# Patch-embedding, Mamba and mixture-of-experts tower in raw Bass: new ordering of softplus reads on two engines, and one load semaphore per expert-weight slot

A Trainium2 kernel in raw Bass, reviewed for correctness before it was run.

## The reference

~~~python
import numpy as np
import jax
import jax.numpy as jnp
def _softmax(x, axis=-1):
    return jax.nn.softmax(x, axis=axis)
def _gelu(x):
    return jax.nn.gelu(x, approximate=True)
def _silu(x):
    return jax.nn.silu(x)
def _sigmoid(x):
    return jax.nn.sigmoid(x)
def _layernorm(x, axis=-1, eps=1e-05):
    m = jnp.mean(x, axis=axis, keepdims=True)
    v = jnp.var(x, axis=axis, keepdims=True)
    return (x - m) / jnp.sqrt(v + eps)
def _scatter_add(tgt, idx, src, axis=0):
    return tgt.at[idx].add(src)
def _segment_sum(src, seg, n):
    return jax.ops.segment_sum(src, seg, n)
kernel_name = 'mk_vit_tower_postln_d1_tok_img768_r4_59afe6'
def setup_inputs(seed: int=0):
    np.random.seed(seed)
    _w = jnp.asarray
    def _rec_inputs():
        import jax
        import jax.numpy as jnp
        _rk = jax.random.key(seed)
        x = -0.000222058 + 0.999998 * jax.random.normal(jax.random.fold_in(_rk, 1), (4, 3, 128, 128), jnp.float32)
        return x
    x = _rec_inputs()
    def _L0_tok_setup():
        import jax, jax.numpy as jnp
        import numpy as np
        key = jax.random.key(seed)
        kx, kw, kb = jax.random.split(key, 3)
        B, C, H, Wd = (32, 3, 128, 128)
        P, E = (16, 192)
        x = jax.random.normal(kx, (B, C, H, Wd), dtype=jnp.float32)
        W = jax.random.normal(kw, (P * P, E), dtype=jnp.float32) * 0.02
        b = jax.random.normal(kb, (E,), dtype=jnp.float32) * 0.02
        return {'x': x, 'W': W, 'b': b}
    _L0_tok_all = _L0_tok_setup()
    _L0_tok_in = {k: v for k, v in _L0_tok_all.items() if k in ('W', 'b')}
    del _L0_tok_all
    def _L0_attn_setup():
        import jax, jax.numpy as jnp
        import numpy as np
        D_MODEL = 192
        EXPAND = 2
        D_INNER = EXPAND * D_MODEL
        D_STATE = 64
        D_CONV = 4
        DT_RANK = (D_MODEL + 15) // 16
        BATCH = 8
        SEQ = 1024
        LN_EPS = 1e-05
        def _mamba_block(x, ln_w, ln_b, in_proj_w, conv_w, conv_b, x_proj_w, dt_proj_w, dt_proj_b, A_log, D, out_proj_w):
            mu = jnp.mean(x, axis=-1, keepdims=True)
            var = jnp.mean(jnp.square(x - mu), axis=-1, keepdims=True)
            xn = (x - mu) * jax.lax.rsqrt(var + LN_EPS) * ln_w + ln_b
            xz = jnp.einsum('bld,ed->ble', xn, in_proj_w)
            xc, z = jnp.split(xz, 2, axis=-1)
            xt = jnp.transpose(xc, (0, 2, 1))
            xconv = jax.lax.conv_general_dilated(xt, conv_w, window_strides=(1,), padding=[(D_CONV - 1, 0)], dimension_numbers=('NCH', 'OIH', 'NCH'), feature_group_count=D_INNER)
            xs = jax.nn.silu(jnp.transpose(xconv, (0, 2, 1)) + conv_b)
            dbl = jnp.einsum('bld,ed->ble', xs, x_proj_w)
            dtp, Bm, Cm = jnp.split(dbl, [DT_RANK, DT_RANK + D_STATE], axis=-1)
            dt = jax.nn.softplus(jnp.einsum('blr,dr->bld', dtp, dt_proj_w) + dt_proj_b)
            A = -jnp.exp(A_log)
            def step(h, inp):
                dt_t, B_t, C_t, x_t = inp
                dA = jnp.exp(dt_t[:, :, None] * A)
                h = dA * h + dt_t[:, :, None] * B_t[:, None, :] * x_t[:, :, None]
                y_t = jnp.einsum('bdn,bn->bd', h, C_t)
                return (h, y_t)
            h0 = jnp.zeros((x.shape[0], D_INNER, D_STATE), xs.dtype)
            seq_in = (jnp.transpose(dt, (1, 0, 2)), jnp.transpose(Bm, (1, 0, 2)), jnp.transpose(Cm, (1, 0, 2)), jnp.transpose(xs, (1, 0, 2)))
            _, ys = jax.lax.scan(step, h0, seq_in)
            y = jnp.transpose(ys, (1, 0, 2)) + xs * D
            y = y * jax.nn.silu(z)
            out = jnp.einsum('bld,ed->ble', y, out_proj_w)
            return x + out
        key = jax.random.key(seed)
        ks = jax.random.split(key, 8)
        s = 0.02
        x = jax.random.normal(ks[0], (BATCH, SEQ, D_MODEL), jnp.float32)
        ln_w = jnp.ones((D_MODEL,), jnp.float32)
        ln_b = jnp.zeros((D_MODEL,), jnp.float32)
        in_proj_w = jax.random.normal(ks[1], (2 * D_INNER, D_MODEL), jnp.float32) * s
        conv_w = jax.random.normal(ks[2], (D_INNER, 1, D_CONV), jnp.float32) * 0.1
        conv_b = jnp.zeros((D_INNER,), jnp.float32)
        x_proj_w = jax.random.normal(ks[3], (DT_RANK + 2 * D_STATE, D_INNER), jnp.float32) * s
        dt_proj_w = jax.random.normal(ks[4], (D_INNER, DT_RANK), jnp.float32) * DT_RANK ** (-0.5)
        dt_init = jax.random.uniform(ks[5], (D_INNER,), jnp.float32) * (0.1 - 0.001) + 0.001
        dt_proj_b = jnp.log(jnp.expm1(dt_init))
        A_log = jnp.log(jnp.broadcast_to(jnp.arange(1, D_STATE + 1, dtype=jnp.float32), (D_INNER, D_STATE)))
        D = jnp.ones((D_INNER,), jnp.float32)
        out_proj_w = jax.random.normal(ks[6], (D_MODEL, D_INNER), jnp.float32) * s
        return {'x': x, 'ln_w': ln_w, 'ln_b': ln_b, 'in_proj_w': in_proj_w, 'conv_w': conv_w, 'conv_b': conv_b, 'x_proj_w': x_proj_w, 'dt_proj_w': dt_proj_w, 'dt_proj_b': dt_proj_b, 'A_log': A_log, 'D': D, 'out_proj_w': out_proj_w}
    _L0_attn_all = _L0_attn_setup()
    _L0_attn_in = {k: v for k, v in _L0_attn_all.items() if k in ('ln_w', 'ln_b', 'in_proj_w', 'conv_w', 'conv_b', 'x_proj_w', 'dt_proj_w', 'dt_proj_b', 'A_log', 'D', 'out_proj_w')}
    del _L0_attn_all
    def _L0_ffn_setup():
        import jax, jax.numpy as jnp
        import numpy as np
        from jax import lax
        B, T, H = (2, 256, 192)
        E = 64
        I = 64
        TOP_K = 8
        key = jax.random.key(seed)
        k0, k1, k2, k3, k4 = jax.random.split(key, 5)
        hidden_states = jax.random.normal(k0, (B, T, H), dtype=jnp.float32)
        router_w = jax.random.normal(k1, (E, H), dtype=jnp.float32) * 0.02
        w_gate = jax.random.normal(k2, (E, H, I), dtype=jnp.float32) * 0.02
        w_up = jax.random.normal(k3, (E, H, I), dtype=jnp.float32) * 0.02
        w_down = jax.random.normal(k4, (E, I, H), dtype=jnp.float32) * 0.02
        return {'hidden_states': hidden_states, 'router_w': router_w, 'w_gate': w_gate, 'w_up': w_up, 'w_down': w_down}
    _L0_ffn_all = _L0_ffn_setup()
    _L0_ffn_in = {k: v for k, v in _L0_ffn_all.items() if k in ('router_w', 'w_gate', 'w_up', 'w_down')}
    del _L0_ffn_all
    return {'x': x, 'L0_tok_W': _L0_tok_in['W'], 'L0_tok_b': _L0_tok_in['b'], 'L0_attn_ln_w': _L0_attn_in['ln_w'], 'L0_attn_ln_b': _L0_attn_in['ln_b'], 'L0_attn_in_proj_w': _L0_attn_in['in_proj_w'], 'L0_attn_conv_w': _L0_attn_in['conv_w'], 'L0_attn_conv_b': _L0_attn_in['conv_b'], 'L0_attn_x_proj_w': _L0_attn_in['x_proj_w'], 'L0_attn_dt_proj_w': _L0_attn_in['dt_proj_w'], 'L0_attn_dt_proj_b': _L0_attn_in['dt_proj_b'], 'L0_attn_A_log': _L0_attn_in['A_log'], 'L0_attn_D': _L0_attn_in['D'], 'L0_attn_out_proj_w': _L0_attn_in['out_proj_w'], 'L0_ffn_router_w': _L0_ffn_in['router_w'], 'L0_ffn_w_gate': _L0_ffn_in['w_gate'], 'L0_ffn_w_up': _L0_ffn_in['w_up'], 'L0_ffn_w_down': _L0_ffn_in['w_down']}
def reference(x, L0_tok_W, L0_tok_b, L0_attn_ln_w, L0_attn_ln_b, L0_attn_in_proj_w, L0_attn_conv_w, L0_attn_conv_b, L0_attn_x_proj_w, L0_attn_dt_proj_w, L0_attn_dt_proj_b, L0_attn_A_log, L0_attn_D, L0_attn_out_proj_w, L0_ffn_router_w, L0_ffn_w_gate, L0_ffn_w_up, L0_ffn_w_down):
    import jax
    import jax.numpy as jnp
    def _L0_tok_ref(x, W, b):
        import jax, jax.numpy as jnp
        import numpy as np
        B, C, H, Wd = x.shape
        P = int(np.sqrt(W.shape[0]))
        Hp, Wp = (H // P, Wd // P)
        patches = x.reshape(B, C, Hp, P, Wp, P).transpose(0, 1, 2, 4, 3, 5)
        patches = patches.reshape(B, C * Hp * Wp, P * P)
        return jnp.einsum('bnp,pe->bne', patches, W) + b
    def _L0_attn_ref(x, ln_w, ln_b, in_proj_w, conv_w, conv_b, x_proj_w, dt_proj_w, dt_proj_b, A_log, D, out_proj_w):
        import jax, jax.numpy as jnp
        import numpy as np
        D_MODEL = 192
        EXPAND = 2
        D_INNER = EXPAND * D_MODEL
        D_STATE = 64
        D_CONV = 4
        DT_RANK = (D_MODEL + 15) // 16
        BATCH = 8
        SEQ = 1024
        LN_EPS = 1e-05
        def _mamba_block(x, ln_w, ln_b, in_proj_w, conv_w, conv_b, x_proj_w, dt_proj_w, dt_proj_b, A_log, D, out_proj_w):
            mu = jnp.mean(x, axis=-1, keepdims=True)
            var = jnp.mean(jnp.square(x - mu), axis=-1, keepdims=True)
            xn = (x - mu) * jax.lax.rsqrt(var + LN_EPS) * ln_w + ln_b
            xz = jnp.einsum('bld,ed->ble', xn, in_proj_w)
            xc, z = jnp.split(xz, 2, axis=-1)
            xt = jnp.transpose(xc, (0, 2, 1))
            xconv = jax.lax.conv_general_dilated(xt, conv_w, window_strides=(1,), padding=[(D_CONV - 1, 0)], dimension_numbers=('NCH', 'OIH', 'NCH'), feature_group_count=D_INNER)
            xs = jax.nn.silu(jnp.transpose(xconv, (0, 2, 1)) + conv_b)
            dbl = jnp.einsum('bld,ed->ble', xs, x_proj_w)
            dtp, Bm, Cm = jnp.split(dbl, [DT_RANK, DT_RANK + D_STATE], axis=-1)
            dt = jax.nn.softplus(jnp.einsum('blr,dr->bld', dtp, dt_proj_w) + dt_proj_b)
            A = -jnp.exp(A_log)
            def step(h, inp):
                dt_t, B_t, C_t, x_t = inp
                dA = jnp.exp(dt_t[:, :, None] * A)
                h = dA * h + dt_t[:, :, None] * B_t[:, None, :] * x_t[:, :, None]
                y_t = jnp.einsum('bdn,bn->bd', h, C_t)
                return (h, y_t)
            h0 = jnp.zeros((x.shape[0], D_INNER, D_STATE), xs.dtype)
            seq_in = (jnp.transpose(dt, (1, 0, 2)), jnp.transpose(Bm, (1, 0, 2)), jnp.transpose(Cm, (1, 0, 2)), jnp.transpose(xs, (1, 0, 2)))
            _, ys = jax.lax.scan(step, h0, seq_in)
            y = jnp.transpose(ys, (1, 0, 2)) + xs * D
            y = y * jax.nn.silu(z)
            out = jnp.einsum('bld,ed->ble', y, out_proj_w)
            return x + out
        return _mamba_block(x, ln_w, ln_b, in_proj_w, conv_w, conv_b, x_proj_w, dt_proj_w, dt_proj_b, A_log, D, out_proj_w)
    def _L0_ffn_ref(hidden_states, router_w, w_gate, w_up, w_down):
        import jax, jax.numpy as jnp
        import numpy as np
        from jax import lax
        B, T, H = (2, 256, 192)
        E = 64
        I = 64
        TOP_K = 8
        b, t, h = hidden_states.shape
        x = hidden_states.reshape(-1, h)
        n = x.shape[0]
        logits = x @ router_w.T
        probs = jax.nn.softmax(logits.astype(jnp.float32), axis=-1)
        top_w, top_i = lax.top_k(probs, TOP_K)
        top_w = top_w / jnp.sum(top_w, axis=-1, keepdims=True)
        top_w = top_w.astype(x.dtype)
        rw = jnp.zeros((n, E), dtype=x.dtype).at[jnp.arange(n)[:, None], top_i].set(top_w)
        def step(acc, inp):
            wg, wu, wd, w = inp
            hmid = jax.nn.silu(x @ wg) * (x @ wu)
            return (acc + w[:, None] * (hmid @ wd), None)
        out, _ = lax.scan(step, jnp.zeros_like(x), (w_gate, w_up, w_down, rw.T))
        return out.reshape(b, t, h)
    h = _L0_tok_ref(x, L0_tok_W, L0_tok_b)
    h = _layernorm(h + _L0_attn_ref(h, L0_attn_ln_w, L0_attn_ln_b, L0_attn_in_proj_w, L0_attn_conv_w, L0_attn_conv_b, L0_attn_x_proj_w, L0_attn_dt_proj_w, L0_attn_dt_proj_b, L0_attn_A_log, L0_attn_D, L0_attn_out_proj_w), axis=-1)
    h = _layernorm(h + _L0_ffn_ref(h, L0_ffn_router_w, L0_ffn_w_gate, L0_ffn_w_up, L0_ffn_w_down), axis=-1)
    return h
_drawn_inputs = setup_inputs
def setup_inputs(seed=0):
    import zlib
    import numpy as np
    out = dict(_drawn_inputs(seed))
    spreads = {'L0_attn_ln_w': (1.0, 0.6),
     'L0_attn_ln_b': (0.0, 0.8),
     'L0_attn_conv_b': (0.0, 0.8),
     'L0_attn_D': (1.0, 0.6)}
    factors = {'L0_attn_in_proj_w': 8.0,
     'L0_attn_conv_w': 8.0,
     'L0_attn_x_proj_w': 8.0,
     'L0_attn_dt_proj_w': 8.0,
     'L0_attn_dt_proj_b': 8.0,
     'L0_attn_A_log': 8.0,
     'L0_attn_out_proj_w': 8.0,
     'L0_ffn_router_w': 8.0,
     'L0_ffn_w_gate': 8.0,
     'L0_ffn_w_up': 8.0,
     'L0_ffn_w_down': 8.0}
    for name, (base, spread) in spreads.items():
        noise = np.random.default_rng([zlib.crc32(name.encode()), seed]).standard_normal(out[name].shape)
        drawn = base * np.exp(spread * noise) if base else spread * noise
        out[name] = jnp.asarray(drawn.astype(out[name].dtype))
    for name, factor in factors.items():
        out[name] = (out[name] * factor).astype(out[name].dtype)
    return out
~~~

## The kernel before

This version failed with a data race:

~~~text
PsumBankConflict: PSUM bank conflict (core 0): DVE READ(pD) and the earlier Activation READ(pD) both use PSUM bank 0, partitions 0-31, and nothing orders them: the earlier instruction is Activation instruction #14 and engine DVE is only synchronized with Activation instructions through #12. Two engines may not access one 2048-byte PSUM bank within the same 32-partition quadrant at the same time, reads included and whether or not their bytes overlap (here partitions 0-127 on Activation and 0-127 on DVE): the bank is one single-ported RAM per partition and the hardware does not arbitrate. On trn2 the NEFF runs to completion and NRT reports TRAINIUM_NC_ERROR_TYPE_PSUM_COLLISION (NRT_EXEC_COMPLETED_WITH_ERR, code 1004), a colliding read can return corrupted data and a colliding Activation or DVE write is mostly dropped; measured for every pairing of a PE write, an Activation read or write and a DVE read or write in one block, clean across quadrants and across banks. Order the two with a semaphore wait, or put them on different banks. (neuron-cc's scheduler fences such pairs, in a pass concourse does not run; Tile serializes the accesses to each PSUM bank.)
Prior Instruction I-1026 : ACT Activation out=[dt.float32@vabs_set+192:[[576, 128], [1, 192]]] in=[dt.float32@pD_set+192:[[1024, 128], [1, 192]], dt.float32@dtb_set+1:[[3, 128], [1, 1]], 1, 0] func=ActivationFunctionType.Abs  update:S[vabs_ready]++1
[cut]
~~~

~~~python
from contextlib import ExitStack
import concourse.bass as bass
from concourse import mybir
F32 = mybir.dt.float32
BF16 = mybir.dt.bfloat16
ALU = mybir.AluOpType
ACT = mybir.ActivationFunctionType
NB = 4
T = 192
TT = 96
E = 192
EK = 96
NC = 3
N = 64
R = 12
CONV = 4
PAIRS = 32
HALF = 32
ROUNDS = 16
SUB = 6
EPS = 1e-5
def log1p_coefficients():
    import numpy as np
    deg = 11
    x = 0.5 + 0.5 * np.cos(np.pi * (np.arange(deg + 1) + 0.5) / (deg + 1))
    y = np.log1p(x) / x
    cheb = np.polynomial.Chebyshev.fit(x, y, deg, domain=[0, 1])
    return [float(c) for c in cheb.convert(kind=np.polynomial.Polynomial).coef]
def vit_mamba_moe(nc, x, tok_w, tok_b, ln_w, ln_b, in_w, conv_w, conv_b, xp_w, dtp_w, dtp_b, a_log, d_skip, out_w,
                  router_w, wgu, wd, ident, eye3, out):
    with ExitStack() as ctx:
        def sb(name, shape, dt=F32):
            return ctx.enter_context(nc.sbuf_tensor(name, shape, dt))
        def bank(name, dt=F32):
            return ctx.enter_context(nc.psum_tensor(name, [128, 512], dt))
        def sem(name):
            return ctx.enter_context(nc.semaphore(name))
        tokw = sb("tokw", [128, 2, E])
        tokb = sb("tokb", [1, E])
        ones = sb("ones", [1, TT])
        lnw = sb("lnw", [EK, 2])
        lnb = sb("lnb", [EK, 2])
        inw = sb("inw", [EK, 2, 2 * NC * 128])
        convw = sb("convw", [128, NC, CONV])
        convb = sb("convb", [128, NC])
        xpw = sb("xpw", [128, NC, R + 4 * 96])
        dtw = sb("dtw", [R, NC * 128])
        dtb = sb("dtb", [128, NC])
        alog = sb("alog", [128, NC, N])
        aneg = sb("aneg", [128, NC, N])
        dsk = sb("dsk", [128, NC])
        outw = sb("outw", [128, NC, E])
        rw_w = sb("rw_w", [EK, 2, 64])
        idn = sb("idn", [128, 128])
        eye = sb("eye", [96, HALF])
        sel_state = sb("sel_state", [96, HALF, 128], BF16)
        sel_expert = sb("sel_expert", [96, HALF, 64], BF16)
        zero_w = sb("zero_w", [1, 128], BF16)
        zero_x = sb("zero_x", [1, 2 * T], BF16)
        xb = sb("xb", [128, 2, T])
        h = sb("h", [TT, 2, E])
        stats = sb("stats", [TT, 2, 6])
        mv = sb("mv", [TT, 2, 2])
        var = sb("var", [TT, 2])
        root = sb("root", [TT, 2])
        newton = sb("newton", [TT, 2])
        rstd = sb("rstd", [TT, 2])
        hn = sb("hn", [TT, 2, E])
        hnT = sb("hnT", [EK, 2, T])
        xpad = sb("xpad", [128, NC, CONV - 1 + T])
        zth = sb("zth", [128, NC, T])
        gate = sb("gate", [128, NC, T])
        cacc = sb("cacc", [128, NC, T])
        cth = sb("cth", [128, NC, T])
        xs = sb("xs", [128, NC, T])
        dtr = sb("dtr", [R, T])
        vabs = sb("vabs", [128, NC, T])
        vexp = sb("vexp", [128, NC, T])
        vmax = sb("vmax", [128, NC, T])
        poly = sb("poly", [128, NC, T])
        dt = sb("dt", [128, NC, T])
        u = sb("u", [128, NC, T])
        bc_split = sb("bc_split", [96, 2, 2, T], BF16)
        bc_rest = sb("bc_rest", [96, 2, 2, T])
        yt = sb("yt", [128, NC, T])
        yg = sb("yg", [128, NC, T])
        res = sb("res", [TT, 2, E])
        h1 = sb("h1", [TT, 2, E])
        h1T = sb("h1T", [EK, 2, T])
        logit = sb("logit", [TT, 2, 64])
        top8 = sb("top8", [TT, 2, 8])
        nmax = sb("nmax", [TT, 2])
        lrest = sb("lrest", [TT, 2, 64])
        lexp = sb("lexp", [TT, 2, 64])
        lmask = sb("lmask", [TT, 2, 64])
        wsum = sb("wsum", [TT, 2])
        winv = sb("winv", [TT, 2])
        wrep = sb("wrep", [TT, 2, 2, 3, HALF])
        rw_split = sb("rw_split", [96, 2, T], BF16)
        rw_rest = sb("rw_rest", [96, 2, T])
        ores = sb("ores", [TT, 2, E])
        outb = sb("outb", [TT, 2, E])
        da = sb("da", [128, SUB, 2, T])
        hs = sb("hs", [128, SUB, 2, T])
        hc = sb("hc", [128, SUB, 2, T])
        cbc = sb("cbc", [128, 2, 2, T])
        gu_w = sb("gu_w", [EK, 2, 2, 2, 128])
        dn_w = sb("dn_w", [128, 2, E])
        rwb = sb("rwb", [128, 2, T])
        gth = sb("gth", [128, 2, T])
        hm1 = sb("hm1", [128, 2, T])
        hm2 = sb("hm2", [128, 2, T])
        hm = sb("hm", [128, 2, T])
        pD = ctx.enter_context(nc.psum_tensor("pD", [128, 2, 512], F32))
        pB = bank("pB")
        pC = bank("pC")
        pY = ctx.enter_context(nc.psum_tensor("pY", [128, 2, 512], F32))
        pG = bank("pG")
        pM = bank("pM")
        def y_of(c):
            return pY[:, c // 2, (c % 2) * T:(c % 2) * T + T]
        def pair(ap, w=T):
            return ap[:, 0:2 * w].rearrange("p (a t) -> p a t", a=2)
        names = """w_in x_in zeros_set ones_set pad_set da_reset a_exp a_ready sel_ready embed_done h_copied hn_ready hnT_done
            hnT_ready in_done xc_copied z_tanh gate_ready z_copied conv_ready conv_tanh xs_ready xp_done dtr_ready bc_ready dtp_done
            vabs_ready vexp_ready vmax_ready u_ready y_zeroed b_filled c_filled c_copied dbx_done da_ready scan_done
            hc_done y_added y_taken yg_ready op_done h1_ready h1T_done h1T_ready rt_done logit_ready nmax_ready lexp_ready
            wrep_ready wT_done rw_ready m_zeroed gu_loaded dn_loaded gu_done dn_done rw_filled rw_copied g_tanh hm2_done
            hm_ready out_ready stored settled var_front root_front var_tail root_tail var_finish root_finish front_v tail_v hm1_done finish_v""".split()
        s = {n: sem(n) for n in names}
        WEIGHTS = [(tokw, tok_w), (tokb, tok_b), (idn, ident), (eye, eye3), (lnw, ln_w), (lnb, ln_b), (inw, in_w),
                   (convw, conv_w), (convb, conv_b), (xpw, xp_w), (dtw, dtp_w), (dtb, dtp_b), (alog, a_log),
                   (dsk, d_skip), (outw, out_w), (rw_w, router_w)]
        W_ALL = 16 * len(WEIGHTS)
        out_v = out.rearrange("b (t p) e -> p (b t) e", t=2)
        DBX0, SCAN0, HC0, YA0, CC0, RC0, GU0, DN0, HM20, HM0 = 3, SUB, SUB, SUB, 1, 1, 2, 2, 1, 2
        block = ctx.enter_context(nc.Block())
        @block.sync
        def _(sp):
            sp.dma_start(xb[:, :, :], x[0]).then_inc(s["x_in"], 16)
            for dst, src in WEIGHTS:
                sp.dma_start(dst[tuple(slice(None) for _ in dst.shape)], src).then_inc(s["w_in"], 16)
            def load_x(b):
                sp.wait_ge(s["embed_done"], b)
                sp.dma_start(xb[:, :, :].rearrange("p k t -> p (k t)"),
                             x.rearrange("b p k t -> p b (k t)")[:, bass.ds(b, 1), :]).then_inc(s["x_in"], 16)
            def load_experts(b):
                with sp.Fori(0, ROUNDS) as i:
                    for j in range(2):
                        sp.wait_ge(s["gu_done"], b * PAIRS + i * 2 + (j + 1))
                        sp.dma_start(gu_w[:, j].rearrange("p k g c -> p (k g c)"),
                                     wgu[:, bass.ds(i * 2 + j, 1), :]).then_inc(s["gu_loaded"], 16)
                        sp.wait_ge(s["dn_done"], b * PAIRS + i * 2 + (j + 1))
                        sp.dma_start(dn_w[:, j, :], wd[:, bass.ds(i * 2 + j, 1), :]).then_inc(s["dn_loaded"], 16)
            def store(b):
                sp.wait_ge(s["out_ready"], b * 2 + 2)
                sp.dma_start(out_v[:, bass.ds(b * 2, 2), :], outb[:, :, :]).then_inc(s["stored"], 16)
            load_experts(0)
            load_x(1)
            store(0)
            with sp.Fori(1, NB - 1) as b:
                load_experts(b)
                load_x(b + 1)
                store(b)
            load_experts(NB - 1)
            store(NB - 1)
            sp.wait_ge(s["stored"], 16 * NB)
        @block.tensor
        def _(pe):
            def front(b):
                pe.wait_ge(s["x_in"], b * 16 + 16)
                if not isinstance(b, int):
                    pe.wait_ge(s["h1_ready"], b)
                for t in range(2):
                    o = pD[0:TT, 0, t * E:(t + 1) * E]
                    for k in range(2):
                        pe.matmul(o, xb[:, k, t * TT:(t + 1) * TT], tokw[:, k, :], start=(k == 0), stop=False)
                    mm = pe.matmul(o, ones[0:1, :], tokb[0:1, :], start=False, stop=True)
                mm.then_inc(s["embed_done"], 1)
                pe.wait_ge(s["hn_ready"], b * 2 + 2)
                if not isinstance(b, int):
                    pe.wait_ge(s["h1T_ready"], b)
                for k in range(2):
                    for t in range(2):
                        mm = pe.transpose(pD[0:EK, 1, k * T + t * TT:k * T + (t + 1) * TT],
                                          hn[:, t, k * EK:(k + 1) * EK], idn[0:TT, 0:TT])
                mm.then_inc(s["hnT_done"], 1)
                pe.wait_ge(s["hnT_ready"], b * 2 + 2)
                if not isinstance(b, int):
                    pe.wait_ge(s["rw_ready"], b)
                    pe.wait_ge(s["rw_copied"], RC0 + b * ROUNDS)
                for m in range(6):
                    o = [pB, pC, pD[:, 0, :]][m // 2][:, (m % 2) * T:(m % 2) * T + T]
                    for k in range(2):
                        mm = pe.matmul(o, inw[:, k, m * 128:(m + 1) * 128], hnT[:, k, :], start=(k == 0), stop=(k == 1))
                    if m % 2:
                        mm.then_inc(s["in_done"], 1)
                pe.wait_ge(s["xs_ready"], b + 1)
                pe.wait_ge(s["xc_copied"], b * 3 + 3)
                pe.wait_ge(s["gate_ready"], b * 3 + 3)
                pe.wait_ge(s["z_tanh"], b * 2 + 2)
                for c in range(NC):
                    mm = pe.matmul(pD[0:R, 1, 0:T], xpw[:, c, 0:R], xs[:, c, :], start=(c == 0), stop=(c == 2))
                mm.then_inc(s["xp_done"], 1)
                for q in range(4):
                    o = [pB, pC][q // 2][0:96, (q % 2) * T:(q % 2) * T + T]
                    for c in range(NC):
                        mm = pe.matmul(o, xpw[:, c, R + q * 96:R + (q + 1) * 96], xs[:, c, :],
                                       start=(c == 0), stop=(c == 2))
                    if q % 2:
                        mm.then_inc(s["xp_done"], 1)
                pe.wait_ge(s["dtr_ready"], b + 1)
                for c in range(NC):
                    o = pD[:, c // 2, (c % 2) * T:(c % 2) * T + T]
                    mm = pe.matmul(o, dtw[:, c * 128:(c + 1) * 128], dtr[:, :], start=True, stop=True)
                mm.then_inc(s["dtp_done"], 1)
            def zero_y(b):
                if not isinstance(b, int):
                    pe.wait_ge(s["y_taken"], b * 3)
                for k in range(2):
                    mm = pe.matmul(pY[:, k, 0:2 * T], zero_w[:, :], zero_x[:, :], start=True, stop=True)
            def fill(b, i, j):
                k = b * PAIRS + i * 2 + j
                for which, bank_, filled in ((0, pB, "b_filled"), (1, pC, "c_filled")):
                    if which == 0:
                        pe.wait_ge(s["dbx_done"], DBX0 + k * 3)
                    else:
                        pe.wait_ge(s["c_copied"], CC0 + k)
                    for e in range(2):
                        n = i * 4 + j * 2 + e
                        mm = pe.matmul(bank_[:, e * T:(e + 1) * T], sel_state[:, bass.ds(n % HALF, 1), :].rearrange("p a m -> p (a m)"),
                                       bc_split[:, which, bass.ds(n // HALF, 1), :].rearrange("p a t -> p (a t)"), start=True, stop=True)
                    mm.then_inc(s[filled], 1)
            def add_y(b, i, j):
                for c in range(NC):
                    v = b * (ROUNDS * SUB) + i * SUB + (j * 3 + c)
                    pe.wait_ge(s["hc_done"], HC0 + 1 + v)
                    for e in range(2):
                        mm = pe.matmul(y_of(c), idn[:, :], hc[:, j * 3 + c, e, :], start=False, stop=False,
                                       skip_group_check=True)
                    mm.then_inc(s["y_added"], 1)
            def scan(b):
                zero_y(b)
                pe.wait_ge(s["bc_ready"], b * 2 + 2)
                for j in range(2):
                    fill(b, 0, j)
                with pe.Fori(0, ROUNDS - 1) as i:
                    for j in range(2):
                        fill(b, i + 1, j)
                        add_y(b, i, j)
                for j in range(2):
                    add_y(b, ROUNDS - 1, j)
            def tail(b):
                pe.wait_ge(s["yg_ready"], b + 1)
                for t in range(2):
                    for c in range(NC):
                        mm = pe.matmul(pD[0:TT, 0, t * E:(t + 1) * E], yg[:, c, t * TT:(t + 1) * TT], outw[:, c, :],
                                       start=(c == 0), stop=(c == 2))
                mm.then_inc(s["op_done"], 1)
                pe.wait_ge(s["h1_ready"], b + 1)
                for k in range(2):
                    for t in range(2):
                        mm = pe.transpose(pD[0:EK, 1, k * T + t * TT:k * T + (t + 1) * TT],
                                          h1[:, t, k * EK:(k + 1) * EK], idn[0:TT, 0:TT])
                mm.then_inc(s["h1T_done"], 1)
                pe.wait_ge(s["h1T_ready"], b + 1)
                for t in range(2):
                    for k in range(2):
                        mm = pe.matmul(pB[0:TT, t * 64:(t + 1) * 64], h1T[:, k, t * TT:(t + 1) * TT], rw_w[:, k, :],
                                       start=(k == 0), stop=(k == 1))
                mm.then_inc(s["rt_done"], 1)
                pe.wait_ge(s["wrep_ready"], b * 2 + 2)
                for hf in range(2):
                    for t in range(2):
                        mm = pe.transpose(pC[0:96, hf * T + t * TT:hf * T + (t + 1) * TT],
                                          wrep[:, t, hf].rearrange("p s e -> p (s e)"), idn[0:TT, 0:TT])
                mm.then_inc(s["wT_done"], 1)
            def zero_moe(b):
                if not isinstance(b, int):
                    pe.wait_ge(s["out_ready"], b * 2)
                pe.matmul(pM[0:TT, 0:2 * E], zero_w[:, 0:TT], zero_x[:, :], start=True, stop=True)
            def expert_weights(b, i):
                pe.wait_ge(s["rw_ready"], b + 1)
                pe.wait_ge(s["rw_copied"], RC0 + b * ROUNDS + i)
                for j in range(2):
                    ex = i * 4 + j * 2
                    mm = pe.matmul(pC[:, j * T:(j + 1) * T],
                                   sel_expert[:, bass.ds(ex % HALF, 2), :].rearrange("p a m -> p (a m)"),
                                   rw_split[:, bass.ds(ex // HALF, 1), :].rearrange("p a t -> p (a t)"),
                                   start=True, stop=True)
                mm.then_inc(s["rw_filled"], 1)
            def gate_up(b, i, j):
                k = b * PAIRS + i * 2 + j
                pe.wait_ge(s["gu_loaded"], k * 16 + 16)
                pe.wait_ge(s["hm2_done"], HM20 + k)
                for g in range(2):
                    for c in range(2):
                        mm = pe.matmul(pG[:, g * 256:g * 256 + T], gu_w[:, j, c, g, :], h1T[:, c, :],
                                       start=(c == 0), stop=(c == 1))
                mm.then_inc(s["gu_done"], 1)
            def down(b, i, j):
                k = b * PAIRS + i * 2 + j
                pe.wait_ge(s["dn_loaded"], k * 16 + 16)
                pe.wait_ge(s["hm_ready"], HM0 + 1 + k)
                for t in range(2):
                    mm = pe.matmul(pM[0:TT, t * E:(t + 1) * E], hm[:, j, t * TT:(t + 1) * TT], dn_w[:, j, :],
                                   start=False, stop=False, skip_group_check=True)
                mm.then_inc(s["dn_done"], 1)
            def moe(b):
                zero_moe(b)
                with pe.Fori(0, ROUNDS) as i:
                    expert_weights(b, i)
                    gate_up(b, i, 0)
                    gate_up(b, i, 1)
                    down(b, i, 0)
                    down(b, i, 1)
            pe.wait_ge(s["w_in"], W_ALL)
            pe.wait_ge(s["ones_set"], 1)
            pe.wait_ge(s["zeros_set"], 1)
            pe.wait_ge(s["sel_ready"], 1)
            def image(b):
                front(b)
                scan(b)
                tail(b)
                moe(b)
            image(0)
            with pe.Fori(1, NB) as b:
                image(b)
        @block.scalar
        def _(act):
            def norm_root(kind, b):
                act.wait_ge(s["var_" + kind], b + 1)
                act.activation(root[:, :], var[:, :], ACT.Sqrt).then_inc(s["root_" + kind], 1)
            def front(b):
                norm_root("front", b)
                act.wait_ge(s["hnT_done"], b + 1)
                for k in range(2):
                    act.activation(hnT[:, k, :], pD[0:EK, 1, k * T:(k + 1) * T], ACT.Identity,
                                   bias=lnb[:, k:k + 1], scale=lnw[:, k:k + 1]).then_inc(s["hnT_ready"], 1)
                act.wait_ge(s["in_done"], b * 3 + 1)
                for c in range(2):
                    act.activation(xpad[:, c, CONV - 1:], pB[:, c * T:(c + 1) * T], ACT.Copy).then_inc(s["xc_copied"], 1)
                act.wait_ge(s["in_done"], b * 3 + 2)
                act.activation(xpad[:, 2, CONV - 1:], pC[:, 0:T], ACT.Copy).then_inc(s["xc_copied"], 1)
                act.activation(zth[:, 0, :], pC[:, T:2 * T], ACT.Tanh, scale=0.5).then_inc(s["z_tanh"], 1)
                act.wait_ge(s["in_done"], b * 3 + 3)
                act.activation(zth[:, 1:3, :], pair(pD[:, 0, :]), ACT.Tanh, scale=0.5).then_inc(s["z_tanh"], 1)
                act.wait_ge(s["conv_ready"], b * 3 + 3)
                act.activation(cth[:, :, :], cacc[:, :, :], ACT.Tanh, scale=0.5).then_inc(s["conv_tanh"], 1)
                act.wait_ge(s["xp_done"], b * 3 + 1)
                act.activation(dtr[:, :], pD[0:R, 1, 0:T], ACT.Copy).then_inc(s["dtr_ready"], 1)
                act.wait_ge(s["dtp_done"], b + 1)
                for c in range(NC):
                    act.activation(vabs[:, c, :], pD[:, c // 2, (c % 2) * T:(c % 2) * T + T], ACT.Abs,
                                   bias=dtb[:, c:c + 1]).then_inc(s["vabs_ready"], 1)
                act.wait_ge(s["vabs_ready"], b * 3 + 3)
                act.activation(vexp[:, :, :], vabs[:, :, :], ACT.Exp, scale=-1.0).then_inc(s["vexp_ready"], 1)
            def decay(b, i, j):
                for c in range(NC):
                    v = b * (ROUNDS * SUB) + i * SUB + (j * 3 + c)
                    act.wait_ge(s["scan_done"], 1 + v)
                    for e in range(2):
                        act.activation(da[:, j * 3 + c, e, 1:T], dt[:, c, 1:T], ACT.Exp,
                                       scale=aneg[:, c, bass.ds(i * 4 + j * 2 + e, 1)]).then_inc(s["da_ready"], 1)
            def copy_c(b, i, j):
                k = b * PAIRS + i * 2 + j
                act.wait_ge(s["c_filled"], 1 + k)
                act.wait_ge(s["hc_done"], HC0 - 3 + k * 3)
                act.activation(cbc[:, j, :, :], pair(pC), ACT.Copy).then_inc(s["c_copied"], 1)
            def scan(b):
                act.wait_ge(s["u_ready"], b + 1)
                with act.Fori(0, ROUNDS) as i:
                    for j in range(2):
                        copy_c(b, i, j)
                        decay(b, i, j)
            def tail(b):
                norm_root("tail", b)
                act.wait_ge(s["h1T_done"], b + 1)
                act.activation(h1T[:, :, :], pair(pD[0:EK, 1, :]), ACT.Copy).then_inc(s["h1T_ready"], 1)
                act.wait_ge(s["logit_ready"], b + 1)
                act.wait_ge(s["nmax_ready"], b + 1)
                for t in range(2):
                    act.activation(lexp[:, t, :], logit[:, t, :], ACT.Exp,
                                   bias=nmax[:, t:t + 1]).then_inc(s["lexp_ready"], 1)
            def moe_round(b, i):
                act.wait_ge(s["rw_filled"], b * ROUNDS + i + 1)
                act.wait_ge(s["hm_ready"], HM0 + b * PAIRS + i * 2)
                act.activation(rwb[:, :, :], pair(pC), ACT.Copy).then_inc(s["rw_copied"], 1)
                for j in range(2):
                    k = b * PAIRS + i * 2 + j
                    act.wait_ge(s["gu_done"], GU0 + 1 + k)
                    act.activation(gth[:, j, :], pG[:, 0:T], ACT.Tanh, scale=0.5).then_inc(s["g_tanh"], 1)
            def moe(b):
                with act.Fori(0, ROUNDS) as i:
                    moe_round(b, i)
            act.wait_ge(s["w_in"], W_ALL)
            act.activation(alog[:, :, :], alog[:, :, :], ACT.Exp).then_inc(s["a_exp"], 1)
            act.wait_ge(s["a_exp"], 1)
            act.mul(aneg[:, :, :], alog[:, :, :], -1.0).then_inc(s["a_ready"], 1)
            act.wait_ge(s["a_ready"], 1)
            act.wait_ge(s["da_reset"], 1)
            def image(b):
                front(b)
                scan(b)
                tail(b)
                moe(b)
                norm_root("finish", b)
            image(0)
            with act.Fori(1, NB) as b:
                image(b)
        @block.vector
        def _(dve):
            class Steps:
                def __init__(self, name, b, per):
                    self.sem, self.base, self.per, self.n = s[name], b * per, per, 0
                def done(self, ins):
                    ins.then_inc(self.sem, 1)
                    self.n += 1
                def wait(self):
                    dve.wait_ge(self.sem, self.base + self.n)
                def end(self):
                    assert self.n == self.per, (self.n, self.per)
            def settle():
                dve.sem_inc(s["settled"], 1)
            def norm_scale(src, st, kind, b):
                for t in range(2):
                    st.done(dve.bn_stats(stats[:, t, :], src[:, t, :]))
                st.wait()
                settle()
                for t in range(2):
                    st.done(dve.bn_aggr(mv[:, t, :], stats[:, t, :]))
                st.wait()
                dve.tensor_scalar(var[:, :], mv[:, :, 1], EPS, None, ALU.add).then_inc(s["var_" + kind], 1)
                dve.wait_ge(s["var_" + kind], b + 1)
                dve.wait_ge(s["root_" + kind], b + 1)
                st.done(dve.reciprocal(rstd[:, :], root[:, :]))
                st.wait()
                st.done(dve.tensor_tensor(newton[:, :], rstd[:, :], rstd[:, :], ALU.mult))
                st.wait()
                st.done(dve.scalar_tensor_tensor(newton[:, :], newton[:, :], -0.5, var[:, :], ALU.mult, ALU.mult))
                st.wait()
                st.done(dve.scalar_tensor_tensor(rstd[:, :], newton[:, :], 1.5, rstd[:, :], ALU.add, ALU.mult))
                st.wait()
            def layer_norm(src, dst, st, kind, b, ready):
                norm_scale(src, st, kind, b)
                for t in range(2):
                    dve.tensor_scalar(dst[:, t, :], src[:, t, :], mv[:, t, 0:1], rstd[:, t:t + 1],
                                      ALU.subtract, ALU.mult).then_inc(ready, 1)
            def split3(parts, rest, src, st, last):
                st.done(dve.tensor_copy(parts[0:96], src))
                st.wait()
                st.done(dve.tensor_tensor(rest[0:96], src, parts[0:96], ALU.subtract))
                st.wait()
                st.done(dve.tensor_copy(parts[32:64], rest[32:64]))
                st.done(dve.tensor_copy(parts[64:96], rest[64:96]))
                st.wait()
                last(dve.tensor_tensor(parts[64:96], rest[64:96], parts[64:96], ALU.subtract))
            def front(b):
                st = Steps("front_v", b, 43)
                dve.wait_ge(s["embed_done"], b + 1)
                st.done(dve.tensor_copy(h[:, :, :], pair(pD[0:TT, 0, :])))
                st.wait()
                layer_norm(h, hn, st, "front", b, s["hn_ready"])
                dve.wait_ge(s["z_tanh"], b * 2 + 1)
                dve.scalar_tensor_tensor(gate[:, 0, :], zth[:, 0, :], 1.0, pC[:, T:2 * T], ALU.add,
                                         ALU.mult).then_inc(s["gate_ready"], 1)
                dve.wait_ge(s["z_tanh"], b * 2 + 2)
                for c in (1, 2):
                    dve.scalar_tensor_tensor(gate[:, c, :], zth[:, c, :], 1.0, pD[:, 0, (c - 1) * T:c * T], ALU.add,
                                             ALU.mult).then_inc(s["gate_ready"], 1)
                dve.wait_ge(s["xc_copied"], b * 3 + 3)
                for k in range(CONV):
                    for c in range(NC):
                        tap, w = xpad[:, c, k:k + T], convw[:, c, k:k + 1]
                        if k == 0:
                            ins = dve.tensor_scalar(cacc[:, c, :], tap, w, convb[:, c:c + 1], ALU.mult, ALU.add)
                        else:
                            ins = dve.scalar_tensor_tensor(cacc[:, c, :], tap, w, cacc[:, c, :], ALU.mult, ALU.add)
                        if k == CONV - 1:
                            ins.then_inc(s["conv_ready"], 1)
                        else:
                            st.done(ins)
                    if k < CONV - 1:
                        st.wait()
                dve.wait_ge(s["conv_tanh"], b + 1)
                st.done(dve.tensor_scalar(cth[:, :, :], cth[:, :, :], 0.5, 0.5, ALU.mult, ALU.add))
                st.wait()
                dve.tensor_tensor(xs[:, :, :], cth[:, :, :], cacc[:, :, :], ALU.mult).then_inc(s["xs_ready"], 1)
                for q, p in ((0, pB), (1, pC)):
                    dve.wait_ge(s["xp_done"], b * 3 + 2 + q)
                    split3(bc_split[:, q], bc_rest[:, q], pair(p[0:96, :]), st,
                           lambda ins: ins.then_inc(s["bc_ready"], 1))
                dve.wait_ge(s["dtp_done"], b + 1)
                for c in range(NC):
                    st.done(dve.tensor_scalar(vmax[:, c, :], pD[:, c // 2, (c % 2) * T:(c % 2) * T + T],
                                              dtb[:, c:c + 1], 0.0, ALU.add, ALU.max))
                dve.wait_ge(s["vexp_ready"], b + 1)
                q = LOG1P_Q
                st.done(dve.tensor_scalar(poly[:, :, :], vexp[:, :, :], q[-1], None, ALU.mult))
                for k in range(len(q) - 2, -1, -1):
                    st.wait()
                    st.done(dve.scalar_tensor_tensor(poly[:, :, :], poly[:, :, :], q[k], vexp[:, :, :], ALU.add, ALU.mult))
                st.wait()
                st.done(dve.tensor_tensor(dt[:, :, :], poly[:, :, :], vmax[:, :, :], ALU.add))
                st.wait()
                dve.tensor_tensor(u[:, :, :], dt[:, :, :], xs[:, :, :], ALU.mult).then_inc(s["u_ready"], 1)
                st.end()
            def products(b, i, j, c):
                m = j * 3 + c
                v = b * (ROUNDS * SUB) + i * SUB + m
                if c == 0:
                    dve.wait_ge(s["b_filled"], 1 + b * PAIRS + i * 2 + j)
                dve.wait_ge(s["scan_done"], SCAN0 - 1 + v)
                dve.tensor_tensor(pair(pD[:, m % 2, :]), u[:, c:c + 1, :].to_broadcast([128, 2, T]), pair(pB),
                                  ALU.mult).then_inc(s["dbx_done"], 1)
            def recur(b, i, j, c):
                m = j * 3 + c
                v = b * (ROUNDS * SUB) + i * SUB + m
                dve.wait_ge(s["dbx_done"], DBX0 + 1 + v)
                dve.wait_ge(s["da_ready"], 2 + v * 2)
                dve.wait_ge(s["hc_done"], 1 + v)
                dve.tensor_tensor_scan(hs[:, m].rearrange("p a t -> p (a t)"), da[:, m].rearrange("p a t -> p (a t)"),
                                       pD[:, m % 2, 0:2 * T], 0.0, ALU.mult, ALU.add).then_inc(s["scan_done"], 1)
            def scan_round(b, i):
                units = [(j, c) for j in range(2) for c in range(NC)]
                for m, (j, c) in enumerate(units):
                    products(b, i, j, c)
                    if m >= 1:
                        recur(b, i, *units[m - 1])
                recur(b, i, *units[-1])
            def scan(b):
                dve.wait_ge(s["u_ready"], b + 1)
                dve.wait_ge(s["vabs_ready"], b * 3 + 3)
                settle()
                with dve.Fori(0, ROUNDS) as i:
                    scan_round(b, i)
            def tail(b):
                dve.wait_ge(s["y_added"], YA0 + (b + 1) * (ROUNDS * SUB))
                for c in range(NC):
                    dve.scalar_tensor_tensor(yt[:, c, :], xs[:, c, :], dsk[:, c:c + 1], y_of(c), ALU.mult,
                                             ALU.add).then_inc(s["y_taken"], 1)
                dve.wait_ge(s["y_taken"], b * 3 + 3)
                dve.scalar_tensor_tensor(yg[:, :, :], yt[:, :, :], 0.5, gate[:, :, :], ALU.mult,
                                         ALU.mult).then_inc(s["yg_ready"], 1)
                st = Steps("tail_v", b, 22)
                dve.wait_ge(s["op_done"], b + 1)
                st.done(dve.scalar_tensor_tensor(res[:, :, :], h[:, :, :], 2.0, pair(pD[0:TT, 0, :]), ALU.mult, ALU.add))
                st.wait()
                norm_scale(res, st, "tail", b)
                st.done(dve.tensor_scalar(h1[:, 0, :], res[:, 0, :], mv[:, 0, 0:1], rstd[:, 0:1], ALU.subtract, ALU.mult))
                st.wait()
                dve.tensor_scalar(h1[:, 1, :], res[:, 1, :], mv[:, 1, 0:1], rstd[:, 1:2], ALU.subtract,
                                  ALU.mult).then_inc(s["h1_ready"], 1)
                dve.wait_ge(s["rt_done"], b + 1)
                dve.tensor_copy(logit[:, :, :], pB[0:TT, 0:128].rearrange("p (t e) -> p t e", t=2)).then_inc(s["logit_ready"], 1)
                dve.wait_ge(s["logit_ready"], b + 1)
                settle()
                for t in range(2):
                    st.done(dve.max(top8[:, t, :], logit[:, t, :]))
                st.wait()
                dve.tensor_scalar(nmax[:, :], top8[:, :, 0], -1.0, None, ALU.mult).then_inc(s["nmax_ready"], 1)
                for t in range(2):
                    st.done(dve.match_replace(lrest[:, t, :], top8[:, t, :], logit[:, t, :], -3.0e38))
                st.wait()
                st.done(dve.tensor_tensor(lmask[:, :, :], lrest[:, :, :], logit[:, :, :], ALU.not_equal))
                st.wait()
                dve.wait_ge(s["lexp_ready"], b * 2 + 2)
                for t in range(2):
                    st.done(dve.scalar_tensor_tensor(lmask[:, t, :], lmask[:, t, :], 1.0, lexp[:, t, :], ALU.mult, ALU.mult,
                                                     accum_out=wsum[:, t:t + 1]))
                st.wait()
                st.done(dve.reciprocal(winv[:, :], wsum[:, :]))
                st.wait()
                for t in range(2):
                    dve.tensor_scalar(wrep[:, t].rearrange("p a s e -> p a s e"),
                                      lmask[:, t, :].rearrange("p (a o e) -> p a o e", a=2, o=1).to_broadcast([TT, 2, 3, HALF]),
                                      winv[:, t:t + 1], 0.5, ALU.mult, ALU.mult).then_inc(s["wrep_ready"], 1)
                dve.wait_ge(s["wT_done"], b + 1)
                split3(rw_split, rw_rest, pair(pC[0:96, :]), st, lambda ins: ins.then_inc(s["rw_ready"], 1))
                st.end()
            def moe_pair(b, i, j):
                k = b * PAIRS + i * 2 + j
                dve.wait_ge(s["g_tanh"], 1 + k)
                dve.wait_ge(s["hm2_done"], HM20 + k)
                dve.scalar_tensor_tensor(hm1[:, j, :], gth[:, j, :], 1.0, pG[:, 0:T], ALU.add,
                                         ALU.mult).then_inc(s["hm1_done"], 1)
                dve.wait_ge(s["hm1_done"], 1 + k)
                dve.wait_ge(s["hm_ready"], HM0 - 1 + k)
                dve.tensor_tensor(hm2[:, j, :], hm1[:, j, :], pG[:, 256:256 + T], ALU.mult).then_inc(s["hm2_done"], 1)
            def moe(b):
                with dve.Fori(0, ROUNDS) as i:
                    for j in range(2):
                        moe_pair(b, i, j)
            def finish(b):
                st = Steps("finish_v", b, 9)
                dve.wait_ge(s["dn_done"], DN0 + (b + 1) * PAIRS)
                if not isinstance(b, int):
                    dve.wait_ge(s["stored"], b * 16)
                st.done(dve.tensor_tensor(ores[:, :, :], h1[:, :, :], pair(pM[0:TT, :]), ALU.add))
                st.wait()
                layer_norm(ores, outb, st, "finish", b, s["out_ready"])
                st.end()
            dve.memset(zero_w[:, :], 0.0)
            dve.memset(zero_x[:, :], 0.0).then_inc(s["zeros_set"], 1)
            dve.memset(ones[:, :], 1.0).then_inc(s["ones_set"], 1)
            dve.memset(xpad[:, :, 0:CONV - 1], 0.0).then_inc(s["pad_set"], 1)
            dve.memset(da[:, :, :, 0:1], 0.0).then_inc(s["da_reset"], 1)
            dve.wait_ge(s["pad_set"], 1)
            dve.wait_ge(s["w_in"], W_ALL)
            dve.tensor_copy(sel_state[:, :, :], eye[:, :].rearrange("p (a o) -> p a o", o=1).to_broadcast([96, HALF, 128]))
            dve.tensor_copy(sel_expert[:, :, :], eye[:, :].rearrange("p (a o) -> p a o", o=1).to_broadcast([96, HALF, 64])
                            ).then_inc(s["sel_ready"], 1)
            def image(b):
                front(b)
                scan(b)
                tail(b)
                moe(b)
                finish(b)
            image(0)
            with dve.Fori(1, NB) as b:
                image(b)
        @block.gpsimd
        def _(pool):
            for name, n in (("dbx_done", DBX0), ("scan_done", SCAN0), ("hc_done", HC0), ("y_added", YA0),
                            ("c_copied", CC0), ("rw_copied", RC0), ("gu_done", GU0), ("dn_done", DN0),
                            ("hm2_done", HM20), ("hm_ready", HM0)):
                pool.sem_inc(s[name], n)
            def scan(b):
                with pool.Fori(0, ROUNDS) as i:
                    for j in range(2):
                        k = b * PAIRS + i * 2 + j
                        pool.wait_ge(s["c_copied"], CC0 + 1 + k)
                        for c in range(NC):
                            m = j * 3 + c
                            v = b * (ROUNDS * SUB) + i * SUB + m
                            pool.wait_ge(s["scan_done"], SCAN0 + 1 + v)
                            pool.wait_ge(s["y_added"], 1 + v)
                            pool.tensor_tensor(hc[:, m], hs[:, m], cbc[:, j], ALU.mult).then_inc(s["hc_done"], 1)
            def moe(b):
                with pool.Fori(0, ROUNDS) as i:
                    for j in range(2):
                        k = b * PAIRS + i * 2 + j
                        pool.wait_ge(s["hm2_done"], HM20 + 1 + k)
                        pool.wait_ge(s["rw_copied"], RC0 + b * ROUNDS + i + 1)
                        pool.wait_ge(s["dn_done"], 1 + k)
                        pool.tensor_tensor(hm[:, j, :], hm2[:, j, :], rwb[:, j, :], ALU.mult).then_inc(s["hm_ready"], 1)
            scan(0)
            moe(0)
            with pool.Fori(1, NB) as b:
                scan(b)
                moe(b)
LOG1P_Q = log1p_coefficients()
def kernel(**inputs):
    import numpy as np
    import concourse.bacc as bacc
    from concourse import mybir as mb
    from concourse.bass_utils import run_bass_kernel_spmd as run
    a = {k: np.asarray(v) for k, v in inputs.items()}
    p = "L0_attn_"
    def chunks(w, n):
        return w.reshape(n, w.shape[0] // n, *w.shape[1:]).swapaxes(0, 1)
    xp = a[p + "x_proj_w"]
    rows = [xp[:R]] + [xp[R + q * HALF:R + (q + 1) * HALF] for q in range(4) for _ in range(3)]
    gate, up = a["L0_ffn_w_gate"], a["L0_ffn_w_up"]
    gu = np.stack([gate, up]).reshape(2, PAIRS, 2, 2, EK, 64)
    arrays = {
        "x": a["x"].reshape(NB, 3, 8, 16, 8, 16).transpose(0, 3, 5, 1, 2, 4).reshape(NB, 2, 128, T).transpose(0, 2, 1, 3),
        "tok_w": chunks(a["L0_tok_W"], 2),
        "tok_b": a["L0_tok_b"].reshape(1, E),
        "ln_w": a[p + "ln_w"].reshape(2, EK).T,
        "ln_b": a[p + "ln_b"].reshape(2, EK).T,
        "in_w": chunks(a[p + "in_proj_w"].T, 2),
        "conv_w": chunks(a[p + "conv_w"].reshape(NC * 128, CONV), NC),
        "conv_b": a[p + "conv_b"].reshape(NC, 128).T,
        "xp_w": chunks(np.concatenate(rows).T, NC),
        "dtp_w": a[p + "dt_proj_w"].T,
        "dtp_b": a[p + "dt_proj_b"].reshape(NC, 128).T,
        "a_log": chunks(a[p + "A_log"], NC),
        "d_skip": a[p + "D"].reshape(NC, 128).T,
        "out_w": chunks(a[p + "out_proj_w"].T, NC),
        "router_w": chunks(a["L0_ffn_router_w"].T, 2),
        "wgu": gu.transpose(4, 1, 3, 0, 2, 5).reshape(EK, PAIRS, 512),
        "wd": a["L0_ffn_w_down"].reshape(PAIRS, 128, E).transpose(1, 0, 2),
        "ident": np.eye(128, dtype=np.float32),
        "eye3": np.tile(np.eye(HALF, dtype=np.float32), (3, 1)),
    }
    arrays = {k: np.ascontiguousarray(v) for k, v in arrays.items()}
    nc = bacc.Bacc("TRN2", target_bir_lowering=False, num_devices=1)
    aps = {k: nc.dram_tensor(k, v.shape, mb.dt.from_np(v.dtype), kind="ExternalInput").ap() for k, v in arrays.items()}
    out = nc.dram_tensor("out", (NB, T, E), F32, kind="ExternalOutput").ap()
    vit_mamba_moe(nc, out=out, **aps)
    r = run(nc, [arrays], core_ids=[0])
    return r.results[0]["out"]
~~~

## The change

The kernel runs four images through patch embedding, a selective-scan block and a 64-expert top-8 MLP, with all synchronisation written by hand. This version makes VectorE read the dt projection in `pD` only after ScalarE has finished its Abs pass over the same banks, so the two engines take turns on each PSUM bank. It also gives each of the two expert-weight slots its own load semaphore, so that a wait counts only the transfer into the slot about to be used.

~~~diff
--- before.py
+++ after.py
@@ -124,9 +124,9 @@
         names = """w_in x_in zeros_set ones_set pad_set da_reset a_exp a_ready sel_ready embed_done h_copied hn_ready hnT_done
             hnT_ready in_done xc_copied z_tanh gate_ready z_copied conv_ready conv_tanh xs_ready xp_done dtr_ready bc_ready dtp_done
             vabs_ready vexp_ready vmax_ready u_ready y_zeroed b_filled c_filled c_copied dbx_done da_ready scan_done
             hc_done y_added y_taken yg_ready op_done h1_ready h1T_done h1T_ready rt_done logit_ready nmax_ready lexp_ready
-            wrep_ready wT_done rw_ready m_zeroed gu_loaded dn_loaded gu_done dn_done rw_filled rw_copied g_tanh hm2_done
+            wrep_ready wT_done rw_ready m_zeroed gu_loaded0 gu_loaded1 dn_loaded0 dn_loaded1 gu_done dn_done rw_filled rw_copied g_tanh hm2_done
             hm_ready out_ready stored settled var_front root_front var_tail root_tail var_finish root_finish front_v tail_v hm1_done finish_v""".split()
         s = {n: sem(n) for n in names}
         WEIGHTS = [(tokw, tok_w), (tokb, tok_b), (idn, ident), (eye, eye3), (lnw, ln_w), (lnb, ln_b), (inw, in_w),
                    (convw, conv_w), (convb, conv_b), (xpw, xp_w), (dtw, dtp_w), (dtb, dtp_b), (alog, a_log),
@@ -148,11 +148,11 @@
                 with sp.Fori(0, ROUNDS) as i:
                     for j in range(2):
                         sp.wait_ge(s["gu_done"], b * PAIRS + i * 2 + (j + 1))
                         sp.dma_start(gu_w[:, j].rearrange("p k g c -> p (k g c)"),
-                                     wgu[:, bass.ds(i * 2 + j, 1), :]).then_inc(s["gu_loaded"], 16)
+                                     wgu[:, bass.ds(i * 2 + j, 1), :]).then_inc(s[f"gu_loaded{j}"], 16)
                         sp.wait_ge(s["dn_done"], b * PAIRS + i * 2 + (j + 1))
-                        sp.dma_start(dn_w[:, j, :], wd[:, bass.ds(i * 2 + j, 1), :]).then_inc(s["dn_loaded"], 16)
+                        sp.dma_start(dn_w[:, j, :], wd[:, bass.ds(i * 2 + j, 1), :]).then_inc(s[f"dn_loaded{j}"], 16)
             def store(b):
                 sp.wait_ge(s["out_ready"], b * 2 + 2)
                 sp.dma_start(out_v[:, bass.ds(b * 2, 2), :], outb[:, :, :]).then_inc(s["stored"], 16)
             load_experts(0)
@@ -290,18 +290,18 @@
                                    start=True, stop=True)
                 mm.then_inc(s["rw_filled"], 1)
             def gate_up(b, i, j):
                 k = b * PAIRS + i * 2 + j
-                pe.wait_ge(s["gu_loaded"], k * 16 + 16)
+                pe.wait_ge(s[f"gu_loaded{j}"], b * (ROUNDS * 16) + i * 16 + 16)
                 pe.wait_ge(s["hm2_done"], HM20 + k)
                 for g in range(2):
                     for c in range(2):
                         mm = pe.matmul(pG[:, g * 256:g * 256 + T], gu_w[:, j, c, g, :], h1T[:, c, :],
                                        start=(c == 0), stop=(c == 1))
                 mm.then_inc(s["gu_done"], 1)
             def down(b, i, j):
                 k = b * PAIRS + i * 2 + j
-                pe.wait_ge(s["dn_loaded"], k * 16 + 16)
+                pe.wait_ge(s[f"dn_loaded{j}"], b * (ROUNDS * 16) + i * 16 + 16)
                 pe.wait_ge(s["hm_ready"], HM0 + 1 + k)
                 for t in range(2):
                     mm = pe.matmul(pM[0:TT, t * E:(t + 1) * E], hm[:, j, t * TT:(t + 1) * TT], dn_w[:, j, :],
                                    start=False, stop=False, skip_group_check=True)
@@ -489,9 +489,9 @@
                 for q, p in ((0, pB), (1, pC)):
                     dve.wait_ge(s["xp_done"], b * 3 + 2 + q)
                     split3(bc_split[:, q], bc_rest[:, q], pair(p[0:96, :]), st,
                            lambda ins: ins.then_inc(s["bc_ready"], 1))
-                dve.wait_ge(s["dtp_done"], b + 1)
+                dve.wait_ge(s["vabs_ready"], b * 3 + 3)
                 for c in range(NC):
                     st.done(dve.tensor_scalar(vmax[:, c, :], pD[:, c // 2, (c % 2) * T:(c % 2) * T + T],
                                               dtb[:, c:c + 1], 0.0, ALU.add, ALU.max))
                 dve.wait_ge(s["vexp_ready"], b + 1)
@@ -529,9 +529,8 @@
                         recur(b, i, *units[m - 1])
                 recur(b, i, *units[-1])
             def scan(b):
                 dve.wait_ge(s["u_ready"], b + 1)
-                dve.wait_ge(s["vabs_ready"], b * 3 + 3)
                 settle()
                 with dve.Fori(0, ROUNDS) as i:
                     scan_round(b, i)
             def tail(b):
~~~

## The check

The check is the build for the chip, then a run in the instruction-level simulator with its race detector on. The run must end, and the outputs must be finite and agree with the reference within bounds. The ways it can end:

A. it passes
B. a data race: two accesses to the same memory (SBUF, PSUM or DRAM) that nothing orders, a PSUM bank conflict among them
C. a semaphore race: a wait that different increments can meet, or an increment or clear that is not ordered with a wait and can change what the wait sees
D. deadlock or hang: instructions wait on each other for ever, whether the build finds the cycle, the simulator stops, or the run times out
E. NaN or inf turns up in an output or on the way
F. wrong values: finite, but they differ from the reference by more than the check allows
G. a read of memory that was never written or still holds another tile's data, or an access out of bounds
H. the build refuses the kernel: no space, an operand or instruction that the hardware rules do not allow, or a check of the builder such as low-precision accumulation
I. the chip stops the program with an error

## The review, before the run

**The reported conflict.** `vmax` now follows `dve.wait_ge(s["vabs_ready"], b * 3 + 3)`, which covers all three Abs reads of both `pD` banks. ScalarE waited `dtp_done` first, so the PE writes are ordered transitively. Dropping the same wait from `scan` is safe because VectorE has already passed it. There is no cycle: Abs needs only `dtp_done`, and `bc_ready` precedes the new wait.

**Load semaphores.** Per slot there are 16 loads per image. The wait `b*(ROUNDS*16)+i*16+16` is 16 on the first trip and 1024 on the last. The next load into a slot needs `gu_done >= k+1`. With offset 2 that means gate_up k-2 has finished, and it had itself waited for that slot's earlier load. `dn_loaded0/1` follow the same pattern. No semaphore now has two counted loads in flight, except `w_in`, which is waited only at its full total. `x_in` and `stored` are serialised by `embed_done` and `out_ready`.

**PSUM in the scan.**
- `pB`: PE refills at `dbx_done >= 3+3k`, so all products of pair k-1 are done. VectorE reads after `b_filled`.
- `pC`: PE refills at `c_copied >= 1+k`; ScalarE reads after `c_filled`.
- `pD`: VectorE only. Product v waits `scan_done >= 5+v`, so scan v-2 has released bank `m % 2`. SUB is even, so the parity holds across rounds.
- `pY`: PE only until `y_added >= 6+96(b+1)`. Re-zeroing waits `y_taken`.

**PSUM in tail and MoE.**
- PE overwrites `pC` in the tail after the final `copy_c`, ordered through Pool's `c_copied` wait and `hc_done`.
- Expert selection waits `rw_ready` and `rw_copied`.
- `pG`: VectorE reads after `g_tanh`; PE refills after `hm2_done >= 1+k`.
- `pM`: re-zeroing waits `out_ready`.
- The next image's in-projection waits `rw_ready` and all `rw_copied` before reusing `pB` and `pC`.

**SBUF rings.**
- `da` (`scan_done >= 1+v`), `hs` (`hc_done >= 1+v`) and `hc` (`y_added >= 1+v`) each wait for use v-6.
- `cbc` waits `hc_done >= 3+3k`, which is pair k-2.
- `hm2` and `hm` wait for k-2, and `rwb` waits for all earlier rounds.
- Same-engine reads after writes are waited directly or transitively. `h1[:,1]` goes through PE and `rt_done`. The zero column of `da` goes through `da_reset`, ScalarE and `da_ready`.

**Initial credits.** Pool's `sem_inc` precedes the other engine's first increment in each case. For example, VectorE first raises `dbx_done` after `b_filled`, which PE raises only after seeing `dbx_done >= 3`.

**Progress.** `fill(k+2)` needs the products of pair k+1, hence scan 3(k+1) and hc 3k-3. That hc needs only much older `add_y` work, already issued. In the MoE, SP's load of pair k needs only gate_up and down of k-2.

**Counts.** `front_v` totals 43, `tail_v` 22 and `finish_v` 9, matching the asserted values. There are 77 named semaphores.

**Accumulation and initialisation.** The zero matmuls cover 384 columns with start=True, so the later start=False matmuls add onto written elements. Other groups finish before another start in their bank. `xpad` columns 0:3, `da` column 0, and the loaded tiles are all written before use.

**Layouts and numerics.** Patch order, triple bf16 splits, Horner log1p, tanh-based SiLU, the 0.5 folded into routing weights and 2h+out all agree with the reference. `aneg` reaches about -2.8e14, but its exponentials stay between 0 and 1. The remaining risk is a near-tie at the eighth expert, or the reduction used by `accum_out=wsum`.

**Least trusted place.** The code after `front`: the long transitive chains in scan and MoE, which the earlier failing run gives no evidence of having reached. Every chain closes on paper.

A 77%, B 8%, C 3%, D 2%, E 1%, F 5%, G 1%, H 2%, I 1%.

Forecast: A

## The result

The version passed the check.

## Why

**The reported conflict is closed.** The earlier run, which failed, decides this place. Its message names an ACT Abs reading `pD_set+192` with bias `dtb_set+1`, which is the `c=1` pass. Counting ScalarE's instructions from one (Exp, mul, Sqrt, two `hnT`, three `xpad` copies, two z Tanh, the conv Tanh, the `dtr` copy, Abs, Abs), #14 is that Abs in image 0 and #12 is the `dtr` copy. VectorE had reached `vmax` through `dtp_done`, which orders it after `dtr_ready` and so only after #12.

The new line `dve.wait_ge(s["vabs_ready"], b * 3 + 3)` sits directly before the `vmax` loop. It counts all three Abs reads of image b, so both `pD` banks are free of ScalarE. The PE writes stay ordered, because ScalarE waits `dtp_done` before its first Abs. A wait of `b * 3 + 1` would have left Abs `c=1` unordered against `vmax` on bank 0, the same kind of conflict. Waiting makes no cycle, since Abs needs nothing that VectorE does later.

**The line taken out of `scan` was redundant.** `products` overwrites `pD`, but VectorE has already passed the same `vabs_ready` value in `front`, in program order.

**Load semaphores.** Pair k goes to slot j. SP issues its load after `gu_done >= k+1`. With the credit of 2, gate_ups 0 to k-2 are done, and gate_up k-2 had itself waited for the previous load into that slot. Each per-slot semaphore therefore has one load in flight. PE's wait `b * (ROUNDS * 16) + i * 16 + 16` matches 16 loads of 16 per image, ending at 1024. `dn_loaded0` and `dn_loaded1` follow the same arithmetic through `dn_done`.

Keeping the old `k * 16 + 16` on a per-slot semaphore would have hung (not run). PE, at the head of gate_up 1, would want 32 on `gu_loaded1`, where pair 1's load gives only 16. SP's next load into slot 1 is pair 3, later in its loop, and wants `gu_done >= 4`, which needs gate_up 1. PE would wait for SP and SP for PE.

**Scan rings.** `products` waits `scan_done >= 5 + v` against a credit of 6, so scan v-2 has left the bank `m % 2`. `da`, `hs` and `hc` each wait for use v-6, one full ring of `SUB`. `copy_c` waits for the hc of pair k-2. `fill` of pair k+2 is issued before `add_y` of pair k; its C half needs the copy of pair k+1, hence hc up to 3k-1, hence `add_y` up to 3k-7, which is already issued.

**PSUM accumulation.** `zero_y` and `zero_moe` write 384 columns with `start=True`, so the later `start=False` matmuls add onto set bits. The Trainium skill's PSUM page says that a matmul without that flag adds only where the bit is set.

**What the evidence does not settle.** The earlier run stopped in image 0's `front`, so nothing shows whether the shared load semaphores would have been refused. The skill's DMA page does say that two DMAs in flight on one semaphore can satisfy a wait early. No run has only one half of the change. The numerical margin is not shown either.

## On a chip

The Trainium skill's ScalarE activation page says that Exp and Sqrt on the chip are table cubics, off by up to 165 and 58 ULP on [1,2). A small shift could move a near-tie at the eighth expert, where the router keeps exactly eight; the code shows that sensitivity, and no chip run is shown.

## The review in hindsight

The forecast was right. The deciding step was following the new wait both ways: `vabs_ready` at `b * 3 + 3` "covers all three Abs reads of both `pD` banks", and "Abs needs only `dtp_done`", so the wait orders the readers without a cycle. The per-slot counts were worked out to the last trip, and the check that a slot's previous load had been waited for is what makes one semaphore per slot sound.

One gap is real but did no harm. The progress argument for `fill(k+2)` covers only the B half, through the products. The C half is another chain: `c_copied`, then `copy_c`'s wait on `hc_done`, then Pool's wait on `y_added`. Counted out, it needs `add_y` only up to 3k-7, so the conclusion stands.

The remark that the earlier run gives no evidence about the code after `front` was sound, since that run stopped at the `vmax` read in image 0.

## What to carry to other kernels

When two engines both read the same 32-partition quadrant of a PSUM bank that a third has filled, waiting for the producer is not enough: the readers must also be ordered with each other, as the earlier failure shows. Check that the wait counts every read of the first engine, over every bank in use.

When one counting semaphore is split per slot, recompute the wait from the loads that slot receives per loop and per outer trip, and confirm that the slot's next load cannot start before its last one was waited for.
